# A change to a kernel

A Trainium2 kernel in Tile for eight cores. Each change is traced through the code before it is run; then its result is given, and at the end why.

## The inputs

From the reference program:

~~~python
kernel_name = 'mk_hybrid_d1_jaxref_r8_0e3858'
~~~

The reference program's inputs, by name, type and shape, before any split over the cores:

~~~text
L0_attn_a_hidden_states: bfloat16 [4, 1024, 128]
L0_attn_a_Wq: bfloat16 [128, 128]
L0_attn_a_bq: bfloat16 [128]
L0_attn_a_Wk: bfloat16 [128, 128]
L0_attn_a_bk: bfloat16 [128]
L0_attn_a_Wv: bfloat16 [128, 128]
L0_attn_a_bv: bfloat16 [128]
L0_attn_a_Wo: bfloat16 [128, 128]
L0_attn_a_bo: bfloat16 [128]
L0_attn_b_Wq: bfloat16 [128, 128]
L0_attn_b_bq: bfloat16 [128]
L0_attn_b_Wk: bfloat16 [128, 128]
L0_attn_b_bk: bfloat16 [128]
L0_attn_b_Wv: bfloat16 [128, 128]
L0_attn_b_bv: bfloat16 [128]
L0_attn_b_Wo: bfloat16 [128, 128]
L0_attn_b_bo: bfloat16 [128]
L0_ffn_gate_w: bfloat16 [32, 128]
L0_ffn_gate_bias: bfloat16 [32]
L0_ffn_expert_gate: bfloat16 [32, 64, 128]
L0_ffn_expert_up: bfloat16 [32, 64, 128]
L0_ffn_expert_down: bfloat16 [32, 128, 64]
L0_ffn_shared_gate: bfloat16 [128, 128]
L0_ffn_shared_up: bfloat16 [128, 128]
L0_ffn_shared_down: bfloat16 [128, 128]
~~~

## The kernel

This version passes the check below. Parts that the changes do not touch are left out, as marked.

~~~python
from contextlib import ExitStack
import numpy as np
import ml_dtypes
import concourse.bass as bass
import concourse.tile as tile
from concourse import mybir
from concourse.libnrt import (
    PhysicalAddress,
    get_dma_mask_from_physical,
    logical_to_physical_core_id,
)
from concourse.kernels.custom_comms.operand import DstId, remote_transfer
F32 = mybir.dt.float32
F32R = mybir.dt.float32r
BF16 = mybir.dt.bfloat16
F16 = mybir.dt.float16
I32 = mybir.dt.int32
ACT = mybir.ActivationFunctionType
ALU = mybir.AluOpType
AX = mybir.AxisListType
NC = 8
S, E = 1024, 128
OWN = 512
LH, RH = 25, 9
NK = LH + OWN + RH
QB = 86
NB = 6
SCALE = 8.0 ** -0.5
NEG = -1e30
SAFE = 60.0
def input_shard_spec():
    return {"L0_attn_a_hidden_states": (("core_a", "core_b"), None, None)}
def _block(b):
    nq = min(QB, OWN - QB * b)
    return nq, nq + LH + RH
# ... lines 36 to 48 left out
def _window_table():
    i = (np.arange(2)[:, None, None] * OWN + np.arange(OWN)[None, :, None])
    j = i - LH + np.arange(LH + RH + 1)[None, None, :]
    cs = i // 10 * 10
    ok = ((j >= cs) & (j < np.minimum(cs + 10, S))) | ((j >= i - 25) & (j < cs))
    ok &= (j >= 0) & (j < S)
    return np.where(ok, 0.0, NEG).reshape(2, 8, 64 * (LH + RH + 1)).astype(ml_dtypes.bfloat16)
def _const_f32():
    c = np.zeros((128, 148), np.float32)
    c[:, :128] = np.eye(128)
    for j in range(4):
        c[:, 128 + j] = (np.arange(128) // 8) % 4 == j
    c[:, 132:] = np.arange(128)[:, None] // 8 == np.arange(16)
    return c
def kernel(tc, ins, outs):
# ... lines 64 to 66 left out
    V, A, P, T = nc.vector, nc.scalar, nc.gpsimd, nc.tensor
# ... lines 68 to 73 left out
    with (
        nc.allow_low_precision(reason="fp16/bf16 operands with fp32 accumulation"),
        nc.allow_non_contiguous_dma(reason="small bias loads"),
        tc.tile_pool(name="const", bufs=1) as cp,
        tc.tile_pool(name="work", bufs=2) as wp,
        tc.tile_pool(name="big", bufs=1) as bp,
        tc.tile_pool(name="rot3", bufs=3) as rp,
        tc.tile_pool(name="epool", bufs=5) as ep,
        tc.tile_pool(name="dram", bufs=2, space=bass.MemoryType.DRAM) as dp,
        tc.tile_pool(name="ps_s", bufs=3, space=bass.MemoryType.PSUM) as pss,
        tc.tile_pool(name="ps_m", bufs=1, space=bass.MemoryType.PSUM) as psm,
        tc.tile_pool(name="ps_a", bufs=1, space=bass.MemoryType.PSUM) as psa,
        ExitStack() as ctx,
    ):
        xs = bp.tile([128, OWN], F16, name="xs")
        xr = bp.tile([128, OWN], F16, name="xr")
        gas = [bp.tile([128, 8, 2, E], BF16, name=f"ga{hx}") for hx in range(2)]
        ctx.enter_context(tc.manual_schedule())
        xo = cp.tile([128, 4, E], BF16, name="xo")
# ... lines 93 to 95 left out
        xh = cp.tile([LH + RH, E], BF16, name="xh")
        cf = cp.tile([128, 148], F32, name="cf")
# ... lines 98 to 101 left out
        nhalf = cp.tile([128, 8], F32, name="nhalf")
        V.memset(nhalf[:], -0.5)
        idb = cp.tile([128, 128], BF16, name="idb")
        hblk = cp.tile([128, 16], BF16, name="hblk")
        ones = cp.tile([16, 128], F32, name="ones")
        V.memset(ones[:], 1.0)
        consts = cp.tile([128, 2], F32, name="consts")
# ... lines 109 to 114 left out
        def load_w(eng, k):
            w = cp.tile([g(k).shape[0], 128], BF16, name=k + "_n")
            eng.dma_start(out=w[:], in_=g(k)[:, :])
            wn[k] = w
# ... lines 119 to 121 left out
        mk = cp.tile([128, NB, 128], BF16, name="mk")
# ... lines 123 to 125 left out
        bcol_b = cp.tile([128, 4], BF16, name="bcol_b")
        bcols = ("attn_a_bq", "attn_a_bv", "attn_b_bq", "attn_b_bk")
        nc.sync.dma_start(out=bcol_b[:, 0:1], in_=g(bcols[0])[:].unsqueeze(1))
        brow = cp.tile([128, 3, 128], BF16, name="brow")
        brows = ("attn_a_bo", "attn_b_bo", "attn_b_bv")
        dperm = dp.tile([16, 128, 2, 64], BF16, name="dperm")
# ... lines 132 to 134 left out
        egT = cp.tile([128, 16, 128], BF16, name="egT")
        nc.sync.dma_start_transpose(
            egT[:].rearrange("p e i -> p (e i)"), g("ffn_expert_gate").rearrange("e i h -> (e i) h"))
        euT = cp.tile([128, 16, 128], BF16, name="euT")
        nc.sync.dma_start_transpose(
            euT[:].rearrange("p e i -> p (e i)"), g("ffn_expert_up").rearrange("e i h -> (e i) h"))
        edT = cp.tile([128, 16, 128], BF16, name="edT")
        nc.sync.dma_start_transpose(
            edT[:].rearrange("p e h -> p (e h)"), dperm[:].rearrange("e h s i -> (e h) (s i)"))
        gb_b = cp.tile([128, 32], BF16, name="gb_b")
        def late_loads():
            load_w(nc.gpsimd, small[3])
            nc.gpsimd.dma_start(out=bcol_b[:, 1:2], in_=g(bcols[1])[:].unsqueeze(1))
            nc.gpsimd.dma_start(out=brow[:, 0], in_=g(brows[0])[:].unsqueeze(0).to_broadcast([128, 128]))
            for k in small[4:]:
                load_w(nc.gpsimd, k)
            for i, k in list(enumerate(brows))[1:]:
                nc.gpsimd.dma_start(out=brow[:, i], in_=g(k)[:].unsqueeze(0).to_broadcast([128, 128]))
            nc.gpsimd.dma_start(out=gb_b[:], in_=g("ffn_gate_bias")[:].unsqueeze(0).to_broadcast([128, 32]))
            for i in range(2, 4):
                nc.gpsimd.dma_start(out=bcol_b[:, i:i + 1], in_=g(bcols[i])[:].unsqueeze(1))
        def transpose_w(keys, dts):
            ps = psm.tile([128, 512], F32, name="m")
            pb = ps[:].bitcast(BF16)
            for i, k in enumerate(keys):
                n = g(k).shape[0]
                T.transpose(pb[:, 128 * i:128 * i + n], wn[k][:], idb[:n, :n])
            for i, (k, dt) in enumerate(zip(keys, dts)):
                n = g(k).shape[0]
                w = cp.tile([128, n], dt, name=k)
                V.tensor_copy(w[:], pb[:, 128 * i:128 * i + n])
                wT[k] = w
        def ln_stats(src, n, t):
            st = wp.tile([128, 4, 6], F32, name="ln_st")
            mv = wp.tile([128, 4, 2], F32, name="ln_mv", bufs=4)
            for i in range(t):
                V.bn_stats(st[:n, i], src[:n, i])
            for i in range(t):
                V.bn_aggr(mv[:n, i], st[:n, i])
            rr = wp.tile([128, 4], F32, name="ln_rr", bufs=4)
            P.tensor_scalar(rr[:n, :t], mv[:n, :t, 1], 1e-5, 1.0, ALU.add, ALU.mult)
            P.tensor_tensor(rr[:n, :t], rr[:n, :t], nhalf[:n, :t], ALU.pow)
            return mv, rr
        def ln_apply(dst, src, n, t, mvrr):
            mv, rr = mvrr
            for i in range(t):
                V.tensor_scalar(dst[:n, i], src[:n, i], mv[:n, i, 0:1], rr[:n, i:i + 1],
                                ALU.subtract, ALU.mult)
        def safe_heads(sq_q, sq_k, bank):
# ... lines 184 to 187 left out
            mx = wp.tile([128, 2, 16], F32, name="sh_mx")
# ... lines 189 to 195 left out
            m2 = wp.tile([16, 2], F32, name="sh_m2")
            V.tensor_reduce(m2[:], ps[0:16, 0:256].rearrange("h (a t) -> h a t", a=2), axis=AX.X, op=ALU.max)
            ok = wp.tile([16, 1], F32, name="sh_ok")
            V.tensor_scalar(ok[:], m2[:, 0:1], m2[:, 1:2], SAFE * SAFE, ALU.mult, ALU.is_le)
            yield
            ps = bank()
            T.matmul(ps[:, 0:1], lhsT=ones[:], rhs=ok[:], start=True, stop=True)
            bad = wp.tile([128, 1], I32, name="sh_bad")
            V.tensor_scalar(bad[:], ps[:, 0:1], 15.5, None, ALU.is_lt)
            yield bad
        def when(bad):
            v = P.value_load(bad[0:1, 0:1], min_val=0, max_val=1)
            for arm in tc.Switch({mybir.EngineType.Pool: v}, 2):
                if arm == 1:
                    yield
        def gexp(x):
            P.tensor_tensor(x, consts[:, 0:1].unsqueeze(2).to_broadcast(list(x.shape)), x, ALU.pow)
        def ginv(x):
            P.tensor_tensor(x, x, consts[:, 1:2].to_broadcast(list(x.shape)), ALU.pow)
        def fold(x, n, tmp=None):
            while n > 1:
                h = n // 2
                lo, hi = (x[tuple([slice(None)] * (len(x.shape) - 1) + [sl])] for sl in (slice(0, h), slice(n - h, n)))
                if tmp is not None:
                    d, m = (t[tuple([slice(None)] * (len(x.shape) - 1) + [slice(0, h)])] for t in tmp)
                    P.tensor_tensor(d, lo, hi, ALU.subtract)
                    P.tensor_scalar(m, d, 0.0, None, ALU.is_gt)
                    P.tensor_tensor(lo, lo, m, ALU.mult)
                    P.tensor_scalar(m, d, 0.0, None, ALU.is_le)
                    P.tensor_tensor(hi, hi, m, ALU.mult)
                P.tensor_tensor(lo, lo, hi, ALU.add)
                n -= h
        def strided(a, *dims):
            return bass.AP(a.tensor, a.offset, [a.ap[0], *dims])
        def small_ps():
            return psm.tile([128, 512], F32, name="m")
        def slot_ps():
            return pss.tile([128, 2, 512], F32, name="s")[:, 0]
        def moe_pre(xin, hx, bank=small_ps):
            src = xin[:, 2 * hx:2 * hx + 2]
            st = ln_stats(src, 128, 2)
            yield
            xl = wp.tile([128, 2, E], F32, name="xl_m")
            ln_apply(xl, src, 128, 2, st)
            ps = bank()
            for t in range(2):
                T.transpose(ps[:, 128 * t:128 * t + 128], xl[:, t], ident)
            xT32 = wp.tile([128, 2, 256], F32, name="xT32")[:, 0]
            V.tensor_copy(xT32, ps[:, 0:256])
            xT16 = wp.tile([128, 256], F16, name="xT16")
            A.copy(xT16[:], ps[:, 0:256])
            yield xT16
            pl = bank()
            for t in range(2):
                T.matmul(pl[:, 32 * t:32 * t + 32], lhsT=xT32[:, 128 * t:128 * t + 128], rhs=gw[:],
                         start=True, stop=True, skip_group_check=True)
            th = wp.tile([128, 2, 32], F32, name="th")
            A.activation(th[:].rearrange("p t e -> p (t e)"), pl[:, 0:64], ACT.Tanh, scale=0.5)
            yield
            ch = wp.tile([128, 2, 32], F32, name="ch")
            V.scalar_tensor_tensor(out=ch[:], in0=th[:], scalar=0.5,
                                   in1=gbh[:].unsqueeze(1).to_broadcast([128, 2, 32]), op0=ALU.mult, op1=ALU.add)
            sco = wp.tile([128, 2, 32], F32, name="sco")
            P.tensor_scalar(sco[:], th[:], 0.5, 0.5, ALU.mult, ALU.add)
            mx = wp.tile([128, 2, 4, 8], F32, name="mx")
            for t in range(2):
                for gr in range(4):
                    V.max(mx[:, t, gr], ch[:, t, 8 * gr:8 * gr + 8])
            gs = wp.tile([128, 2, 8], F32, name="gs")
            V.memset(gs[:], -3e38)
            yield
            V.tensor_tensor(gs[:, :, 0:4].unsqueeze(3), mx[:, :, :, 0:1], mx[:, :, :, 1:2], ALU.add)
            gm = wp.tile([128, 2, 8], F32, name="gm")
            for t in range(2):
                V.max(gm[:, t], gs[:, t])
            gsel = wp.tile([128, 2, 4], F32, name="gsel")
            V.tensor_tensor(gsel[:], gs[:, :, 0:4], gm[:, :, 1:2].to_broadcast([128, 2, 4]), ALU.is_ge)
            mkd = wp.tile([128, 2, 32], F32, name="mkd")
            V.tensor_tensor(mkd[:].rearrange("p t (g e) -> p (t g) e", g=4),
                            ch[:].rearrange("p t (g e) -> p (t g) e", g=4),
                            gsel[:].rearrange("p t g -> p (t g)").unsqueeze(2).to_broadcast([128, 8, 8]),
                            ALU.mult)
            m8 = wp.tile([128, 2, 8], F32, name="m8")
            rep = wp.tile([128, 2, 32], F32, name="rep")
# ... lines 280 to 283 left out
            wk = wp.tile([128, 2, 32], F32, name="wk")
            sm = wp.tile([128, 2], F32, name="sm")
            for t in range(2):
                V.scalar_tensor_tensor(out=wk[:, t], in0=rep[:, t], scalar=-1e29, in1=sco[:, t],
                                       op0=ALU.is_lt, op1=ALU.mult, accum_out=sm[:, t:t + 1])
            V.tensor_scalar(sm[:], sm[:], 1e-20, 0.4, ALU.add, ALU.mult)
            V.reciprocal(sm[:], sm[:])
            for t in range(2):
                V.tensor_scalar(wk[:, t], wk[:, t], sm[:, t:t + 1], None, ALU.mult)
            yield
            pw = bank()
            for t in range(2):
                T.transpose(pw[0:32, 128 * t:128 * t + 128], wk[:, t], ident)
            wTs = wp.tile([32, 256], F16, name="wTs")
            V.tensor_copy(wTs[:], pw[0:32, 0:256])
            yield src, xT16, wTs
        def last(gen):
            for r in gen:
                pass
            return r
        def moe_hidden():
            hw = hw_tile()
            return hw[:, 0:17], hw[:, 17:33]
        def hw_tile():
            return wp.tile([128, 33, 256], F16, name="HW")
        def w_dma(wTs, wB):
            wd = dp.tile([32, 256], F16, name="wd")
            nc.sync.dma_start(out=wd[:], in_=wTs[:])
            for h in range(2):
                for s in range(2):
                    (nc.sync, nc.gpsimd)[s].dma_start(
                        out=wB[64 * s:64 * s + 64, 8 * h:8 * h + 8],
                        in_=wd[16 * h:16 * h + 16].rearrange("(e s) t -> s e t", s=2)[s].unsqueeze(0)
                        .to_broadcast([64, 8, 256]))
        def slot_mm(xT16, pp, evac):
            sc = pss.tile([128, 2, 512], F32, name="s")
            n = 2 if pp < 8 else 1
            for kk, (we, ws) in enumerate(((egT, sgT), (euT, suT))):
                for i in range(n):
                    lhsT = we[:, 2 * pp + i] if pp < 8 else ws[:]
                    T.matmul(sc[:, kk, 256 * i:256 * i + 256], lhsT=lhsT, rhs=xT16[:],
                             start=True, stop=True, skip_group_check=True)
            a = wp.tile([128, 512], F16, name="silu", bufs=9)
            A.activation(a[:, 0:256 * n], sc[:, 0, 0:256 * n], ACT.Silu)
            up = sc[:, 1, 0:256 * n]
            if evac:
                ub = wp.tile([128, 512], F16, name="up", bufs=9)
                A.copy(ub[:, 0:256 * n], up)
                up = ub[:, 0:256 * n]
            return a[:, 0:256 * n], up
        def slot_hu(H, pp, au):
            hp = H[:, 2 * pp:2 * pp + au[0].shape[1] // 256].rearrange("p a b -> p (a b)")
            V.tensor_tensor(hp, *au, ALU.mult)
        def moe_mul(eng, H, wB, pp):
            hp = H[:, 2 * pp:2 * pp + 2].rearrange("p a b -> p (a b)")
            eng.tensor_tensor(hp, hp, wB[:, 2 * pp:2 * pp + 2].rearrange("p a b -> p (a b)"), ALU.mult)
        def moe_down(H, acc, prs, last=True):
            for pr in prs:
                for t in range(2):
                    T.matmul(acc[:, 128 * t:128 * t + 128], lhsT=H[:, pr, 128 * t:128 * t + 128],
                             rhs=(edT[:, pr] if pr < 16 else sdT[:]),
                             start=(pr == 16 and t == 0), stop=(last and pr == 15), skip_group_check=True)
        def moe_out(dst, acc, src):
            V.tensor_tensor(dst[:].rearrange("p t e -> p (t e)"), acc[:, 0:256],
                            src.rearrange("p t e -> p (t e)"), ALU.add)
        def step(gen, n=1):
            for _ in range(n):
                r = next(gen, None)
            return r
        xlh = bp.tile([128, 1, E], F32, name="xl_h")
        xl = bp.tile([128, 4, E], F32, name="xl_a")
        st = ln_stats(xo, 128, 4)
        sth = ln_stats(xh[:].unsqueeze(1), LH + RH, 1)
        late_loads()
        V.tensor_copy(idb[:], ident)
        V.tensor_copy(hblk[:], cf[:, 132:148])
        bcol = cp.tile([128, 4], F32, name="bcol")
        bqs = cp.tile([128, 1], F32, name="bqs")
        gbh = cp.tile([128, 32], F32, name="gbh")
# ... lines 363 to 366 left out
        xT = bp.tile([128, NK], F32, name="xT_a")
        pt = pss.tile([128, 2, 512], F32, name="s")
# ... lines 369 to 375 left out
        kT = bp.tile([128, NK], F32R, name="kT_a")
        pk = pss.tile([128, 2, 512], F32, name="s")
# ... lines 378 to 381 left out
        sqk = wp.tile([128, NK], BF16, name="sq_b", bufs=3)
        A.activation(sqk[:], kT[:].bitcast(F32), ACT.Square)
        qm = bp.tile([128, 4, OWN], F32R, name="qm_a")
        pq = pss.tile([128, 2, 512], F32, name="s")
        T.matmul(pq[:, 0], lhsT=wT["attn_a_Wq"][:], rhs=xT[:, LH:LH + OWN], start=True, stop=True)
        q32 = bp.tile([128, 4, E], F32, name="x3")[:].rearrange("p t e -> p (t e)")
# ... lines 388 to 390 left out
        sqq = wp.tile([128, NK], BF16, name="sq_b", bufs=3)
        A.activation(sqq[:, 0:OWN], q32, ACT.Square)
        vb = bp.tile([128, NB, 16, 10], F32R, name="vb_a")
        on = cp.tile([128, NB, 16, 2], F32, name="ones_a")
        vp = bp.tile([128, 8, 4, 160], F16, name="vp")
# ... lines 396 to 398 left out
        pv = pss.tile([128, 2, 512], F32, name="s")
# ... lines 400 to 403 left out
        for b0, b1, i in ((0, 4, 0), (4, 5, 1), (5, 6, 1)):
# ... lines 405 to 408 left out
        oT = bp.tile([128, OWN], F32, name="oT_a")
        pes, os_ = {}, {}
        def keep_warm(ps, n):
            for i in range(n):
                T.matmul(ps[:, i % 2], lhsT=idb[:], rhs=mk[:, 0:4].rearrange("p b k -> p (b k)"),
                         start=True, stop=True, skip_group_check=True)
        def a_qk(b):
            nq, nk = _block(b)
            q0 = QB * b
            pes[b] = wp.tile([128, 4, 4 * QB], F32R, name="pe")
            sc = [pss.tile([128, 2, 512], F32, name="s") for _ in range(2)]
# ... lines 420 to 431 left out
        def a_pv(b, acc=None):
            nq, nk = _block(b)
            if acc is None:
                acc = psa.tile([128, 512], F32, name="a")
            for h in range(16):
                hw = min(16, h + 8)
                T.matmul(acc[:nq, h * 10:hw * 10],
                         lhsT=pes[b][:nk, h // 4, (h % 4) * nq:(h % 4 + 1) * nq],
                         rhs=vb[:nk, b, h:hw, :].rearrange("p h d -> p (h d)"),
                         start=True, stop=True, skip_group_check=True)
            av = acc[:nq, 0:160].rearrange("p (h d) -> p h d", d=10)
            rc = wp.tile([128, 16, 1], F32, name="rc")
            V.reciprocal(rc[:nq], av[:, :, 8:9])
            os_[b] = wp.tile([128, 16, 8], F32, name="o_a")
            V.tensor_tensor(os_[b][:nq], av[:, :, 0:8], rc[:nq].to_broadcast([nq, 16, 8]), ALU.mult)
        def a_tr(b):
            nq, nk = _block(b)
            pt = psm.tile([128, 512], F32, name="m")
            T.transpose(pt[:, 0:nq], os_[b][:nq].rearrange("p h d -> p (h d)"), ident[:nq, :nq])
            V.tensor_scalar(oT[:, QB * b:QB * b + nq], pt[:, 0:nq], bcol[:, 1:2], None, ALU.add)
        def a_exact(bad):
            NW, CK = LH + RH + 1, 64 + LH + RH
            for _ in when(bad):
                qd = dp.tile([128, OWN], F32, name="ax_qd", bufs=1)
                kd = dp.tile([128, NK], F32, name="ax_kd", bufs=1)
                vd = dp.tile([NK, 128], F32, name="ax_vd", bufs=1)
                od = dp.tile([128, OWN], F32, name="ax_od", bufs=1)
# ... lines 459 to 485 left out
                for i0 in (0, 32):
                    def qw(d):
                        return qa[:, 64 * d + i0:64 * d + i0 + 32].unsqueeze(2).to_broadcast([128, 32, NW])
                    def kw(d):
                        return strided(ka[:, CK * d + i0:], (1, 32), (1, NW))
# ... lines 491 to 503 left out
                    ginv(mx)
                    P.tensor_tensor(sc, sc, mx.unsqueeze(2).to_broadcast([128, 32, NW]), ALU.mult)
                    for d in range(8):
                        P.tensor_tensor(tm, sc, strided(va[:, 8 * i0 + d:], (8, 32), (8, NW)), ALU.mult)
                        fold(tm, NW)
                        P.tensor_copy(oa[:, d, i0:i0 + 32].unsqueeze(2), tm[:, :, 0:1])
                for h in range(16):
                    p = slice(8 * h, 8 * h + 8)
                    P.dma_start(out=od[p].rearrange("d (c i) -> c d i", c=8), in_=oa[p])
                P.dma_start(out=oX[:], in_=od[:])
                P.tensor_tensor(oX[:], oX[:], bcol[:, 1:2].to_broadcast([128, OWN]), ALU.add)
        x1 = bp.tile([128, 4, E], F32, name="x1")
        oX = bp.tile([128, OWN], F32, name="x2")
        P.memset(oX[:], 0.0)
        def a_wo(hx):
            c = slice(256 * hx, 256 * hx + 256)
            V.copy_predicated(oT[:, c], bad[:].to_broadcast([128, 256]), oX[:, c])
            ps = psm.tile([128, 512], F32, name="m")
            for t in range(2):
                lhsT = oT[:].rearrange("f (h p t) -> f h t p", h=2, t=2)[:, hx, t]
                T.matmul(ps[:, 128 * t:128 * t + 128], lhsT=lhsT, rhs=wT["attn_a_Wo"][:],
                         start=True, stop=True, skip_group_check=True)
            V.tensor_tensor(x1[:, 2 * hx:2 * hx + 2].rearrange("p t e -> p (t e)"), ps[:, 0:256],
                            xb[:, 2 * hx:2 * hx + 2].rearrange("p t e -> p (t e)"), ALU.add)
        a_qk(0)
        transpose_w(small[3:4], [F32])
        a_qk(1)
        sh = safe_heads([sqq[:, 128 * i:128 * i + 128] for i in range(4)],
                        [sqk[:, c:c + 128] for c in (0, 128, 256, 384, NK - 128)], small_ps)
        step(sh)
        a_pv(0)
        step(sh)
        xb = bp.tile([128, 4, E], F32, name="xb")
        P.tensor_tensor(xb[:], xo[:], brow[:, 0:1].to_broadcast([128, 4, 128]), ALU.add)
        for b in range(2, NB):
            a_qk(b)
            if b == 2:
                V.tensor_copy(bcol[:, 1:4], bcol_b[:, 1:4])
                V.tensor_scalar(bqs[:], bcol[:, 2:3], SCALE, None, ALU.mult)
                V.tensor_scalar(gbh[:], gb_b[:], 0.5, None, ALU.add)
            a_tr(b - 2)
            if b == 5:
                keep_warm(pss.tile([128, 2, 512], F32, name="s"), 4)
                xT0 = step(p0)
            a_pv(b - 1)
            if b == 3:
                transpose_w(small[4:], [F32] + [BF16] * 6 + [F32])
                sgT, suT, sdT, gw = (wT["ffn_" + k] for k in ("shared_gate", "shared_up", "shared_down", "gate_w"))
            if b == 2:
                bad = step(sh)
                a_exact(bad)
            if b == 4:
                a_wo(0)
                p0 = moe_pre(x1, 0)
                step(p0)
        a_pv(NB - 1, slot_ps())
        a_tr(NB - 2)
        step(p0)
        m0 = {8: slot_mm(xT0, 8, True)}
        a_tr(NB - 1)
        a_wo(1)
        m0[0] = slot_mm(xT0, 0, True)
        cc = ctx.enter_context(tc.collective(
            replica_groups=[list(range(NC))], sems=3, shared_outs=[xr[:], gas[0][:], gas[1][:]]))
        x2 = bp.tile([128, 4, E], F32, name="x2")
        x2b = bp.tile([128, 4, E], F32, name="x2b")
        qb = bp.tile([128, 4, OWN], F32, name="qm_a")[:, 0:2].rearrange("p a b -> p (a b)").bitcast(F16)
        qb = qb.rearrange("p (j t) -> p j t", j=4)
        kb = bp.tile([128, NK], F32, name="kT_a")[:, 0:512].bitcast(F16).rearrange("p (s t) -> p s t", s=2)
        qs16 = bp.tile([128, OWN], F16, name="qs_b")
        def b_v(si, t0, n, ps):
            V.tensor_tensor(
                vp[:, 4 * si + t0:4 * si + t0 + n].rearrange("p t g (j c) -> p t (g j) c", c=40)[:, :, :, 0:8],
                ps.rearrange("p (t h d) -> p t h d", t=n, d=8),
                brow[:, 2].rearrange("p (h d) -> p h d", d=8).unsqueeze(1).to_broadcast([128, n, 16, 8]), ALU.add)
        def b_own(hx):
            c = slice(256 * hx, 256 * hx + 256)
            st = ln_stats(x2[:, 2 * hx:2 * hx + 2], 128, 2)
            P.tensor_tensor(x2b[:, 2 * hx:2 * hx + 2], x2[:, 2 * hx:2 * hx + 2],
                            brow[:, 1:2].to_broadcast([128, 2, 128]), ALU.add)
            yield
            xl = wp.tile([128, 2, E], F32, name="xl_m")
            ln_apply(xl, x2[:, 2 * hx:2 * hx + 2], 128, 2, st)
            ps = psm.tile([128, 512], F32, name="m")
            for t in range(2):
                T.transpose(ps[:, 128 * t:128 * t + 128], xl[:, t], ident)
            V.tensor_copy(xs[:, c], ps[:, 0:256])
            yield
            ps = pss.tile([128, 2, 512], F32, name="s")
            T.matmul(ps[:, 0, 0:256], lhsT=wT["attn_b_Wq"][:], rhs=xs[:, c], start=True, stop=True, skip_group_check=True)
            T.matmul(ps[:, 1, 0:256], lhsT=wT["attn_b_Wk"][:], rhs=xs[:, c], start=True, stop=True, skip_group_check=True)
            for t in range(2):
                T.matmul(ps[:, 0, 256 + 128 * t:384 + 128 * t], lhsT=xs[:, c][:, 128 * t:128 * t + 128],
                         rhs=wT["attn_b_Wv"][:], start=True, stop=True, skip_group_check=True)
            q16 = qs16[:, c]
            A.activation(q16, ps[:, 0, 0:256], ACT.Identity, bias=bqs[:], scale=SCALE)
            A.activation(kb[:, 0, c], ps[:, 1, 0:256], ACT.Identity, bias=bcol[:, 3:4])
            for j in range(4):
                V.tensor_scalar(qb[:, j, c], q16, hms[:, j:j + 1], None, ALU.mult)
            b_v(0, 2 * hx, 2, ps[:, 0, 256:512])
            yield
        def moe_both(p0, p1, xT0, m0, x, dst, after0):
            h0, h1 = moe_hidden(), moe_hidden()
            m1 = {}
            def a0(*pps):
                for pp in pps:
                    if pp not in m0:
                        m0[pp] = slot_mm(xT0, pp, True)
            def b0(*pps):
                for pp in pps:
                    slot_hu(h0[0], pp, m0[pp])
            step(p1)
            step(p0)
            a0(1, 2)
            xT1 = step(p1)
            a0(3)
            step(p0)
            step(p1)
            a0(4)
            w_dma(step(p0)[2], h0[1])
            b0(8)
            step(p1)
            a0(5, 6)
            b0(0, 1)
            step(p1)
            b0(2)
            a0(7)
            m1[8] = slot_mm(xT1, 8, True)
            m1[0] = slot_mm(xT1, 0, True)
            w_dma(step(p1)[2], h1[1])
            b0(3, 4, 5, 6, 7)
            for i in range(8):
                if i > 0:
                    m1[i] = slot_mm(xT1, i, i < 4)
                slot_hu(h1[0], (8, *range(8))[i], m1[(8, *range(8))[i]])
                if i < 4:
                    moe_mul(P, *h0, 2 * i)
                if 2 <= i < 6:
                    moe_mul(V, *h0, 2 * i - 3)
            slot_hu(h1[0], 7, m1[7])
            acc = psa.tile([128, 512], F32, name="a")
            moe_down(h0[0], acc, (16, *range(16)))
            for i in range(2):
                moe_mul(P, *h1, i)
                moe_mul(V, *h1, i + 2)
            moe_out(dst[0], acc, x[:, 0:2])
            acc = slot_ps()
            moe_down(h1[0], acc, (16, 4, 5, 6, 7), last=False)
            step(after0)
            for i in range(4, 8):
                moe_mul(V, *h1, i)
            moe_down(h1[0], acc, (8, 9, 10, 11), last=False)
            step(after0)
            moe_down(h1[0], acc, (0, 1, 2, 3, 12, 13, 14, 15))
            moe_out(dst[1], acc, x[:, 2:4])
        o0, o1 = b_own(0), b_own(1)
        moe_both(p0, moe_pre(x1, 1), xT0, m0, x1, (x2[:, 0:2], x2[:, 2:4]), o0)
        step(o1)
        step(o0)
        def send():
            for arm in tc.SwitchCoreId([mybir.EngineType.Pool], n=256):
                dst = logical_to_physical_core_id(arm.logical ^ 1, arm.node_id_4, trn_type="TRN2")
                pa = PhysicalAddress.from_phys(dst)
                mask = get_dma_mask_from_physical(arm.pa.phys, dst)
                cc.remote_dma_fused([remote_transfer(
                    dst_ids=[DstId(rid=pa.rid, pnc=pa.pnc)], dma_engine_mask=mask,
                    remote_sem=cc.sems[0].sem, src=xs[:], dst=xr[:])])
                cc.wait_inc(cc.sems[0], bin(mask).count("1"), acquire=[xr[:]])
        def kv_partner():
            ps = pss.tile([128, 2, 512], F32, name="s")
            T.matmul(ps[:, 0], lhsT=wT["attn_b_Wk"][:], rhs=xr[:], start=True, stop=True)
            for t in range(4):
                T.matmul(ps[:, 1, 128 * t:128 * t + 128], lhsT=xr[:, 128 * t:128 * t + 128],
                         rhs=wT["attn_b_Wv"][:], start=True, stop=True, skip_group_check=True)
            A.activation(kb[:, 1], ps[:, 0], ACT.Identity, bias=bcol[:, 3:4])
            b_v(1, 0, 4, ps[:, 1])
        units = [(qh, kt) for qh in range(2) for kt in range(8)]
        NU = len(units)
        es, ss, dns, pns, oaccs = {}, {}, {}, {}, {}
        x3 = bp.tile([128, 4, E], F32, name="x3")
        def b_scores(qh, kt, p):
            si, t = kt // 4, kt % 4
            sc = [pss.tile([128, 2, 512], F32, name="s") for _ in range(2)]
            for jx in range(2):
                for gg in range(4):
                    T.matmul(sc[gg // 2][:, gg % 2, 256 * jx:256 * jx + 256],
                             lhsT=kb[32 * gg:32 * gg + 32, si, 128 * t:128 * t + 128],
                             rhs=qb[32 * gg:32 * gg + 32, 2 * p + jx, 256 * qh:256 * qh + 256],
                             start=True, stop=True, skip_group_check=True)
            return sc
        def b_pv(acc, pn, kt):
            for j in range(4):
                for gg in range(4):
                    T.matmul(acc[32 * gg:32 * gg + 32, 0:256],
                             lhsT=vp[:, kt, gg, 32 * j:32 * j + 32], rhs=pn[:, j // 2, gg // 2, gg % 2, j % 2],
                             start=(kt == 0 and j == 0), stop=(kt == 7 and j == 3), skip_group_check=True)
        def b_exact(bad):
            for _ in when(bad):
                qd = dp.tile([128, OWN], F16, name="bx_qd", bufs=1)
                kd = dp.tile([32, 128, 32], F16, name="bx_kd", bufs=1)
                vd = dp.tile([S, 128], F16, name="bx_vd", bufs=1)
                od = dp.tile([128, OWN], F32, name="bx_od", bufs=1)
                P.dma_start(out=qd[:], in_=qs16[:])
                for si in range(2):
                    P.dma_start(out=kd[16 * si:16 * si + 16].rearrange("c f j -> f c j"),
                                in_=kb[:, si].rearrange("f (c j) -> f c j", j=32))
                for t in range(8):
                    P.dma_start(out=vd[128 * t:128 * t + 128].rearrange("k (h d) -> k h d", d=8),
                                in_=vp[:, t].rearrange("k g (j c) -> k (g j) c", c=40)[:, :, 0:8])
                qt = wp.tile([128, 4, 128], F16, name="silu", bufs=9)
                o = bp.tile([128, 4, E], F32, name="xb")
# ... lines 715 to 721 left out
                sc = wp.tile([128, 4, 4 * QB], F32R, name="pe")[:].rearrange("p a b -> p (a b)").bitcast(F32)[:, 0:1024]
# ... lines 723 to 730 left out
                for c in range(32):
# ... lines 732 to 735 left out
                    for t0 in (0, 2):
# ... lines 737 to 749 left out
                        P.tensor_copy(tm2, tm[:, :, 0:1])
                        P.tensor_tensor(tm, sc, tm2.to_broadcast([128, 2, 16, 32]), ALU.mult)
                        P.tensor_copy(sj.rearrange("p t j h -> p t h j"), tm)
                        for t in range(2):
                            for j in range(0, 32, 8):
                                P.tensor_tensor(
                                    p_jf[:, j:j + 8].rearrange("p j (h d) -> p (j h) d", d=8),
                                    vc[:, 128 * j:128 * j + 1024].rearrange("p (x d) -> p x d", d=8),
                                    sj[:, t, j:j + 8].rearrange("p j h -> p (j h)").unsqueeze(2)
                                    .to_broadcast([128, 128, 8]), ALU.mult)
                            fold(p_jf.rearrange("p j f -> p f j"), 32)
                            P.tensor_tensor(o[:, t0 + t], o[:, t0 + t], p_jf[:, 0], ALU.add)
                for f in range(0, 128, 16):
                    for t in range(4):
# ... lines 764 to 766 left out
        def qk(m):
            qh, kt = units[m // 2]
            p = m % 2
            if p == 0:
                es[m // 2] = ep.tile([128, 2, 2, 2, 2, 256], BF16, name="e")
            sc = b_scores(qh, kt, p)
            for gp in range(2):
                A.activation(es[m // 2][:, p, gp].rearrange("p i j q -> p i (j q)"), sc[gp][:], ACT.Exp)
        def den(m):
            n, p = m // 2, m % 2
            if p == 0:
                dns[n] = dbank[:, 256 * (n % 2):256 * (n % 2) + 256]
            for i in range(8):
                gp, gi, jx = i // 4, i // 2 % 2, i % 2
                T.matmul(dns[n], lhsT=idb[:], rhs=es[n][:, p, gp, gi, jx],
                         start=(p == 0 and i == 0), stop=(p == 1 and i == 7))
            if p == 1:
                rcp = rp.tile([128, 256], BF16, name="rcp")
                dsb = rp.tile([128, 256], F32, name="dsb")
                V.tensor_copy(dsb[:], dns[n])
                V.reciprocal(rcp[:], dsb[:])
                pns[n] = es[n][:].bitcast(F16)
                for u in range(4):
                    dst = pns[n][:, u // 2, u % 2].rearrange("p i j q -> p (i j) q")
                    src = es[n][:, u // 2, u % 2].rearrange("p i j q -> p (i j) q")
                    share = {2: ((V, 0, 2), (P, 2, 4)), 3: ((P, 0, 4),)}
                    share = {SWITCH_UNIT: {}, NU - 1: {3: ((V, 0, 2), (P, 2, 4))}}.get(n, share)
                    for eng, lo, hi in share.get(u, ((V, 0, 4),)):
                        eng.tensor_tensor(dst[:, lo:hi], src[:, lo:hi],
                                          rcp[:].unsqueeze(1).to_broadcast([128, hi - lo, 256]), ALU.mult)
        def pv(n):
            qh, kt = units[n]
            if kt == 0:
                oaccs[qh] = psa.tile([128, 512], F32, name="a")
            b_pv(oaccs[qh], pns[n], kt)
            if kt == 7:
                obs[qh] = wp.tile([128, 256], F32, name="ob")
                V.tensor_copy(obs[qh][:], oaccs[qh][:, 0:256])
        obs = {}
        def pick(qh):
            V.copy_predicated(obs[qh][:], bad[:].to_broadcast([128, 256]), obX[:, 256 * qh:256 * qh + 256])
        def wo(qh):
            ps = slot_ps()
            for t in range(2):
                T.matmul(ps[:, 128 * t:128 * t + 128], lhsT=obs[qh][:, 128 * t:128 * t + 128],
                         rhs=wT["attn_b_Wo"][:], start=True, stop=True, skip_group_check=True)
            V.tensor_tensor(x3[:, 2 * qh:2 * qh + 2].rearrange("p t e -> p (t e)"), ps[:, 0:256],
                            x2b[:, 2 * qh:2 * qh + 2].rearrange("p t e -> p (t e)"), ALU.add)
        SWITCH_UNIT = 8
        sqs = []
        def square(eng, src):
            sq = wp.tile([128, NK], BF16, name="sq_b", bufs=3)
            if eng is A:
                A.activation(sq[:, 0:OWN], src, ACT.Square)
            else:
                eng.tensor_tensor(sq[:, 0:OWN], src, src, ALU.mult)
            sqs.append([sq[:, 128 * i:128 * i + 128] for i in range(4)])
        obX = bp.tile([128, OWN], F32, name="oT_a")
        qk(0)
        step(o1)
        dbank = psm.tile([128, 512], F32, name="m")
        for m in range(2 * NU):
            if m == 0:
                step(o1)
                send()
                square(P, qs16[:])
                square(P, kb[:, 0])
            if m == 7:
                kv_partner()
            if m + 1 < 2 * NU:
                qk(m + 1)
            if m % 2 == 1 and m >= 7:
                pv(m // 2 - 3)
            if m >= 1:
                den(m - 1)
            if m == 7:
                P.memset(obX[:], 0.0)
            if m == 8:
                square(A, kb[:, 1])
            if m == 11:
                sh = safe_heads(sqs[0], sqs[1] + sqs[2], slot_ps)
            if m in (11, 13, 15):
                bad = step(sh)
            if m == 2 * SWITCH_UNIT + 2:
                b_exact(bad)
            if m == 23:
                pick(0)
            if m == 26:
                wo(0)
                p0 = moe_pre(x3, 0, slot_ps)
            if m == 27:
                step(p0)
            if m == 31:
                xT0 = step(p0)
        den(2 * NU - 1)
        pv(NU - 3)
        m0 = {8: slot_mm(xT0, 8, True)}
        step(p0)
        m0[0] = slot_mm(xT0, 0, True)
        pv(NU - 2)
        m0[1] = slot_mm(xT0, 1, True)
        m0[2] = slot_mm(xT0, 2, True)
        pv(NU - 1)
        pick(1)
        wo(1)
        ov = out.rearrange("b (c h p t) e -> p (b c) h (t e)", c=2, h=2, t=2)
        ys = [bp.tile([128, 2, E], BF16, name=f"y{hx}") for hx in range(2)]
        def gather(hx):
            return cc.remote_dma_broadcast_einops(gas[hx][:], ys[hx][:], remote_sem=cc.sems[1 + hx],
                                                  repeat="R p t e -> S p R t e")
        def store(hx, inc):
            cc.wait_inc(cc.sems[1 + hx], inc, acquire=[gas[hx][:]])
            nc.sync.dma_start(out=ov[:, :, hx], in_=gas[hx][:].rearrange("p r t e -> p r (t e)"))
        def after():
            incs.append(gather(0))
            yield
        incs = []
        moe_both(p0, moe_pre(x3, 1, slot_ps), xT0, m0, x3, ys, after())
        incs.append(gather(1))
        store(0, incs[0])
        store(1, incs[1])
~~~

## The check

Each version is built for the chip and then run in the instruction-level simulator with its race detector on. The run must end, and the outputs must be finite and agree with the reference within bounds. A version can fail by a data race, a semaphore race, a deadlock, NaN or inf, wrong values, a read of memory that it has not written, or a refusal by the build. The simulator fills memory that was never written with NaN and refuses most reads of bytes that still belong to an earlier tile. Tile gives a tile its slot at its first write; tiles of one tag take their slots in the order in which the code first writes them, while other ready work may be reordered; a deadlock over slots is found when the kernel is built.

## Change 1, to the kernel above

~~~diff
--- before.py
+++ after.py
@@ -237,6 +237,7 @@
             yield
             xl = wp.tile([128, 2, E], F32, name="xl_m")
             ln_apply(xl, src, 128, 2, st)
+            yield
             ps = bank()
             for t in range(2):
                 T.transpose(ps[:, 128 * t:128 * t + 128], xl[:, t], ident)
@@ -311,7 +312,7 @@
             nc.sync.dma_start(out=wd[:], in_=wTs[:])
             for h in range(2):
                 for s in range(2):
-                    (nc.sync, nc.gpsimd)[s].dma_start(
+                    nc.sync.dma_start(
                         out=wB[64 * s:64 * s + 64, 8 * h:8 * h + 8],
                         in_=wd[16 * h:16 * h + 16].rearrange("(e s) t -> s e t", s=2)[s].unsqueeze(0)
                         .to_broadcast([64, 8, 256]))
@@ -544,7 +545,7 @@
             a_tr(b - 2)
             if b == 5:
                 keep_warm(pss.tile([128, 2, 512], F32, name="s"), 4)
-                xT0 = step(p0)
+                xT0 = step(p0, 2)
             a_pv(b - 1)
             if b == 3:
                 transpose_w(small[4:], [F32] + [BF16] * 6 + [F32])
@@ -576,7 +577,7 @@
                 vp[:, 4 * si + t0:4 * si + t0 + n].rearrange("p t g (j c) -> p t (g j) c", c=40)[:, :, :, 0:8],
                 ps.rearrange("p (t h d) -> p t h d", t=n, d=8),
                 brow[:, 2].rearrange("p (h d) -> p h d", d=8).unsqueeze(1).to_broadcast([128, n, 16, 8]), ALU.add)
-        def b_own(hx):
+        def b_own(hx, bank):
             c = slice(256 * hx, 256 * hx + 256)
             st = ln_stats(x2[:, 2 * hx:2 * hx + 2], 128, 2)
             P.tensor_tensor(x2b[:, 2 * hx:2 * hx + 2], x2[:, 2 * hx:2 * hx + 2],
@@ -584,7 +585,7 @@
             yield
             xl = wp.tile([128, 2, E], F32, name="xl_m")
             ln_apply(xl, x2[:, 2 * hx:2 * hx + 2], 128, 2, st)
-            ps = psm.tile([128, 512], F32, name="m")
+            ps = bank()
             for t in range(2):
                 T.transpose(ps[:, 128 * t:128 * t + 128], xl[:, t], ident)
             V.tensor_copy(xs[:, c], ps[:, 0:256])
@@ -602,64 +603,75 @@
                 V.tensor_scalar(qb[:, j, c], q16, hms[:, j:j + 1], None, ALU.mult)
             b_v(0, 2 * hx, 2, ps[:, 0, 256:512])
             yield
-        def moe_both(p0, p1, xT0, m0, x, dst, after0):
-            h0, h1 = moe_hidden(), moe_hidden()
-            m1 = {}
+        def moe_both(p0, p1, h0, xT0, m0, x, dst, after0):
+            routed = p0 is None
+            p0 = iter(()) if routed else p0
+            h1 = moe_hidden()
+            m1, done = {}, set()
             def a0(*pps):
                 for pp in pps:
                     if pp not in m0:
                         m0[pp] = slot_mm(xT0, pp, True)
             def b0(*pps):
                 for pp in pps:
-                    slot_hu(h0[0], pp, m0[pp])
+                    if pp not in done:
+                        done.add(pp)
+                        slot_hu(h0[0], pp, m0[pp])
+            def a1(*pps):
+                for pp in pps:
+                    m1[pp] = slot_mm(xT1, pp, pp < 4 or pp == 8)
+            def b1(*pps):
+                for pp in pps:
+                    slot_hu(h1[0], pp, m1[pp])
             step(p1)
             step(p0)
             a0(1, 2)
-            xT1 = step(p1)
+            if routed:
+                b0(8, 0, 1)
+            xT1 = step(p1, 2)
             a0(3)
             step(p0)
             step(p1)
-            a0(4)
-            w_dma(step(p0)[2], h0[1])
+            a0(4, 5)
+            if not routed:
+                w_dma(step(p0)[2], h0[1])
             b0(8)
             step(p1)
-            a0(5, 6)
+            a0(6)
             b0(0, 1)
             step(p1)
             b0(2)
             a0(7)
-            m1[8] = slot_mm(xT1, 8, True)
-            m1[0] = slot_mm(xT1, 0, True)
+            a1(8, 0, 1)
             w_dma(step(p1)[2], h1[1])
+            for i in range(3):
+                moe_mul(P, *h0, i)
             b0(3, 4, 5, 6, 7)
-            for i in range(8):
-                if i > 0:
-                    m1[i] = slot_mm(xT1, i, i < 4)
-                slot_hu(h1[0], (8, *range(8))[i], m1[(8, *range(8))[i]])
-                if i < 4:
-                    moe_mul(P, *h0, 2 * i)
-                if 2 <= i < 6:
-                    moe_mul(V, *h0, 2 * i - 3)
-            slot_hu(h1[0], 7, m1[7])
+            a1(2, 3, 4)
+            for i in range(3, 8):
+                moe_mul(V, *h0, i)
             acc = psa.tile([128, 512], F32, name="a")
             moe_down(h0[0], acc, (16, *range(16)))
-            for i in range(2):
+            b1(8, 0, 1)
+            moe_out(dst[0], acc, x[:, 0:2])
+            step(after0)
+            a1(5)
+            b1(2, 3)
+            a1(6)
+            step(after0)
+            b1(4, 5)
+            a1(7)
+            for i in range(3):
                 moe_mul(P, *h1, i)
-                moe_mul(V, *h1, i + 2)
-            moe_out(dst[0], acc, x[:, 0:2])
-            acc = slot_ps()
-            moe_down(h1[0], acc, (16, 4, 5, 6, 7), last=False)
             step(after0)
-            for i in range(4, 8):
+            b1(6, 7)
+            step(after0)
+            acc = psa.tile([128, 512], F32, name="a")
+            for i in range(3, 8):
                 moe_mul(V, *h1, i)
-            moe_down(h1[0], acc, (8, 9, 10, 11), last=False)
-            step(after0)
-            moe_down(h1[0], acc, (0, 1, 2, 3, 12, 13, 14, 15))
+            moe_down(h1[0], acc, (16, 0, 1, 2, 3, 6, 7, 8, 9, 10, 11, 4, 5, 12, 13, 14, 15))
             moe_out(dst[1], acc, x[:, 2:4])
-        o0, o1 = b_own(0), b_own(1)
-        moe_both(p0, moe_pre(x1, 1), xT0, m0, x1, (x2[:, 0:2], x2[:, 2:4]), o0)
-        step(o1)
-        step(o0)
+        o0, o1 = b_own(0, small_ps), b_own(1, lambda: psa.tile([128, 512], F32, name="a"))
         def send():
             for arm in tc.SwitchCoreId([mybir.EngineType.Pool], n=256):
                 dst = logical_to_physical_core_id(arm.logical ^ 1, arm.node_id_4, trn_type="TRN2")
@@ -679,7 +691,7 @@
             b_v(1, 0, 4, ps[:, 1])
         units = [(qh, kt) for qh in range(2) for kt in range(8)]
         NU = len(units)
-        es, ss, dns, pns, oaccs = {}, {}, {}, {}, {}
+        es, dns, rcps, pns, oaccs = {}, {}, {}, {}, {}
         x3 = bp.tile([128, 4, E], F32, name="x3")
         def b_scores(qh, kt, p):
             si, t = kt // 4, kt % 4
@@ -785,15 +797,18 @@
                 dsb = rp.tile([128, 256], F32, name="dsb")
                 V.tensor_copy(dsb[:], dns[n])
                 V.reciprocal(rcp[:], dsb[:])
-                pns[n] = es[n][:].bitcast(F16)
-                for u in range(4):
-                    dst = pns[n][:, u // 2, u % 2].rearrange("p i j q -> p (i j) q")
-                    src = es[n][:, u // 2, u % 2].rearrange("p i j q -> p (i j) q")
-                    share = {2: ((V, 0, 2), (P, 2, 4)), 3: ((P, 0, 4),)}
-                    share = {SWITCH_UNIT: {}, NU - 1: {3: ((V, 0, 2), (P, 2, 4))}}.get(n, share)
-                    for eng, lo, hi in share.get(u, ((V, 0, 4),)):
-                        eng.tensor_tensor(dst[:, lo:hi], src[:, lo:hi],
-                                          rcp[:].unsqueeze(1).to_broadcast([128, hi - lo, 256]), ALU.mult)
+                rcps[n] = rcp
+        def norm(n):
+            pns[n] = es[n][:].bitcast(F16)
+            rcp = rcps[n]
+            for u in range(4):
+                dst = pns[n][:, u // 2, u % 2].rearrange("p i j q -> p (i j) q")
+                src = es[n][:, u // 2, u % 2].rearrange("p i j q -> p (i j) q")
+                share = {2: ((V, 0, 2), (P, 2, 4)), 3: ((P, 0, 4),)}
+                share = {SWITCH_UNIT: {}, NU - 1: {3: ((P, 0, 4),)}}.get(n, share)
+                for eng, lo, hi in share.get(u, ((V, 0, 4),)):
+                    eng.tensor_tensor(dst[:, lo:hi], src[:, lo:hi],
+                                      rcp[:].unsqueeze(1).to_broadcast([128, hi - lo, 256]), ALU.mult)
         def pv(n):
             qh, kt = units[n]
             if kt == 0:
@@ -821,24 +836,34 @@
             else:
                 eng.tensor_tensor(sq[:, 0:OWN], src, src, ALU.mult)
             sqs.append([sq[:, 128 * i:128 * i + 128] for i in range(4)])
+        def after1():
+            for _ in range(3):
+                step(o0)
+                yield
+            qk(0)
+            yield
+        moe_both(p0, moe_pre(x1, 1), moe_hidden(), xT0, m0, x1, (x2[:, 0:2], x2[:, 2:4]), after1())
         obX = bp.tile([128, OWN], F32, name="oT_a")
-        qk(0)
-        step(o1)
         dbank = psm.tile([128, 512], F32, name="m")
         for m in range(2 * NU):
             if m == 0:
                 step(o1)
-                send()
-                square(P, qs16[:])
-                square(P, kb[:, 0])
             if m == 7:
                 kv_partner()
             if m + 1 < 2 * NU:
                 qk(m + 1)
+            if m in (1, 2):
+                step(o1)
+            if m == 2:
+                send()
+                square(P, qs16[:])
+                square(P, kb[:, 0])
             if m % 2 == 1 and m >= 7:
                 pv(m // 2 - 3)
             if m >= 1:
                 den(m - 1)
+                if m % 2 == 0 and m < 30:
+                    norm(m // 2 - 1)
             if m == 7:
                 P.memset(obX[:], 0.0)
             if m == 8:
@@ -849,26 +874,39 @@
                 bad = step(sh)
             if m == 2 * SWITCH_UNIT + 2:
                 b_exact(bad)
-            if m == 23:
+            if m == 22:
                 pick(0)
-            if m == 26:
+            if m == 24:
                 wo(0)
-                p0 = moe_pre(x3, 0, slot_ps)
+                p0 = moe_pre(x3, 0, lambda: bank0[0]())
+            if m == 25:
+                step(p0)
             if m == 27:
                 step(p0)
-            if m == 31:
+            if m == 29:
+                bank0 = [slot_ps]
                 xT0 = step(p0)
         den(2 * NU - 1)
+        norm(NU - 2)
+        norm(NU - 1)
+        m0 = {8: slot_mm(xT0, 8, True)}
         pv(NU - 3)
-        m0 = {8: slot_mm(xT0, 8, True)}
         step(p0)
         m0[0] = slot_mm(xT0, 0, True)
+        m0[1] = slot_mm(xT0, 1, True)
         pv(NU - 2)
-        m0[1] = slot_mm(xT0, 1, True)
-        m0[2] = slot_mm(xT0, 2, True)
+        step(p0)
+        for i in (2, 3):
+            m0[i] = slot_mm(xT0, i, True)
         pv(NU - 1)
+        for i in (4, 5):
+            m0[i] = slot_mm(xT0, i, True)
         pick(1)
         wo(1)
+        step(p0)
+        bank0[0] = small_ps
+        hid = moe_hidden()
+        w_dma(step(p0)[2], hid[1])
         ov = out.rearrange("b (c h p t) e -> p (b c) h (t e)", c=2, h=2, t=2)
         ys = [bp.tile([128, 2, E], BF16, name=f"y{hx}") for hx in range(2)]
         def gather(hx):
@@ -881,7 +919,7 @@
             incs.append(gather(0))
             yield
         incs = []
-        moe_both(p0, moe_pre(x3, 1, slot_ps), xT0, m0, x3, ys, after())
+        moe_both(None, moe_pre(x3, 1), hid, xT0, m0, x3, ys, after())
         incs.append(gather(1))
         store(0, incs[0])
         store(1, incs[1])
~~~

### Trace

1. Diff, in order.
- `moe_pre`: a `yield` added after `ln_apply`; it touches `xl_m` (2 slots) and makes seven stages.
- `w_dma`: all four broadcasts are now on `nc.sync`; `wd`, `wB`.
- `b == 5`: `step(p0, 2)`.
- `b_own(hx, bank)`: transposes go to `m` (hx 0) or `a` (hx 1).
- `moe_both`: takes `h0`, allows `p0=None`, reorders; second `acc` moves from `s` to `a`. Tags `silu`, `up`, `s`, `a`, `m`, `HW`.
- `norm` split out of `den`; `rcps` added, `ss` removed.
- `after1`: three steps of `o0`, then `qk(0)`.
- Main loop: `o1` stages at m=0,1,2, `send` at m=2, `pick(0)` at 22, `wo(0)` at 24, `p0` at 25/27/29.
- Tail: more `m0` early, `bank0`, `hid`; second `moe_both` called with `None`.

2. Generator stages. `moe_pre` now yields 1 stats, 2 `xl`, 3 `xT16`, 4 `th`, 5 `gs`, 6 `wk`, 7 the tuple. Layer 1 `p0`: b=4 gives 1; `step(p0, 2)` gives 3, so `xT0` is `xT16`; the step after the loop gives 4; inside `moe_both` it reaches 5, 6, then `step(p0)[2]` is 7, a tuple. `p1`: 1, then `step(p1, 2)` = 3 for `xT1`, then 4, 5, 6, and `step(p1)[2]` = 7. The counts match.

3. Layer 2 `p0`: created at m=24, 1 at m=25, 2 at m=27, 3 at m=29. Is `bank0` defined when the lambda calls it? The first `bank()` is in stage 3, and `bank0 = [slot_ps]` is the line before. Stage 4 follows `m0[8]`, 5 follows `pv(NU - 2)`, 6 follows `wo(1)`, 7 is `w_dma(step(p0)[2], hid[1])`, with `pw` in `m`. `dbank` held that slot; its last reader is `V.tensor_copy(dsb[:], dns[n])` of `den(31)`, already issued. Inside `moe_both`, `iter(())` returns None at both plain steps, and the indexed step is under `if not routed`.

4. `w_dma` on `nc.sync`. Operands are F16 to F16, so no cast; the Trainium skill's DMA page ties cast and accumulate to the GpSimd path, and these are plain copies. The same page says two DMAs on one queue are not ordered for a read of written bytes. The read of `wd` after its write is therefore ordered by Tile's tracked wait on a DRAM-pool tile, not by the queue. The four destinations are disjoint: 64 partitions by 8 columns each.

5. `silu` and `up`, 9 slots. Layer 1 allocates m0 in the order 8,0,1,2,3,4,5,6,7, filling nine. `a1(8, 0, 1)` needs the slots of m0[8], m0[0], m0[1]; `b0(8)` and `b0(0, 1)` precede it. `a1(2, 3, 4)` needs m0[2..4]; `b0(2)` and `b0(3, 4, 5, 6, 7)` precede it. a1(5..7) likewise. Layer 2: 8,0..5 exist on entry, `b0(8, 0, 1)` runs early, `a0(6)` and `a0(7)` complete nine, and `done` stops repeats of `slot_hu`. No waiting on a later reader.

6. Could unevacuated `up` in `s` (3 slots) deadlock? `pp < 4 or pp == 8` leaves m1[4..7] in PSUM. a1(4) takes X, a1(5) Y, a1(6) Z: all three held. The next step is `o0` stage 2, whose bank is `small_ps`, not `s`; in layer 2 it is an exhausted generator. `b1(4, 5)` then frees X and Y. a1(7) takes X; `o0` stage 3 takes Y and reads it out in its own stage. `b1(6, 7)` frees Z and X, and `qk(0)` needs two tiles. It closes, because `qk(0)` is the fourth step, after `b1(6, 7)`.

7. `a` (one slot). Layer 1: first `acc` is read by `moe_out(dst[0], ...)` before the second `acc` is first written; that is read by the last `moe_out`; `o1` transposes at m=1 and copies to `xs`; `oaccs[0]` is first written by `pv(0)` at m=7. Layer 2: `oaccs[1]` is copied to `obs[1]` in `pv(15)` before the first `acc`. The chain is sequential.

8. Accumulation. The second list is 16,0,1,2,3,6..11,4,5,12..15: seventeen entries, 16 first, 15 last. `start` on 16, t=0 clears the bank's bits; t=1 then overwrites, as the Trainium skill's PSUM page states for a clear bit. Multiplies: P takes 0..2 and V 3..7 in both halves, each pair once and after its `slot_hu`; for h1, `b1(8, 0, 1)` and `b1(2, 3)` precede P's, and `b1(6, 7)` precedes V's. `wB` is filled by `w_dma` earlier.

9. Does an early `qk` read unwritten `kb` or `qb`? `qk(0)` follows `o0` stage 3, which writes columns 0..255 of `kb[:, 0]` and `qb`. qk(1..3), issued by m=2, use kt 0 and 1, keys 0..255, queries 0..255. qk(4), kt=2, is issued at m=3, after `o1` stage 3 at m=2. Query half 1 is used from qk(16). `vp` for kt=2 is read by pv(2) at m=11.

10. `send` at m=2 comes after `o1` stage 2 (m=1) has written the second half of `xs`, and after stage 3 has written `qs16` and `kb` for `square`. Does Pool's wait stop the other core? Each core issues its remote DMA before its wait, and no data used before `send` comes from the partner. `kv_partner` at m=7 reads `xr` through `acquire=[xr[:]]`.

11. `norm`. At even m from 2 to 28, `den(m-1)` finishes n=m/2-1 and `norm(n)` follows: n 0..13. After the loop, `den(31)`, `norm(14)`, `norm(15)`. pv(12) is at m=31, then 13, 14, 15; all have `pns`. `rcp` has three slots, with at most 14 and 15 pending. `e` has five: es[n] is first written at m=2n-1, and pv(n-5) was issued at m=2n-3.

12. `pick(0)` at m=22: `obs[0]` comes from pv(7) at m=21, `obX` from the memset at m=7 and `b_exact` at m=18. `wo(0)` at 24 writes `x3[:, 0:2]` before the stats at 25. `o0` stage 1 reads `x2[:, 0:2]` after `moe_out(dst[0], ...)`; `o1` stage 1 is after `moe_both`.

13. `HW`, two slots: `h0` then `h1` in layer 1, `hid` then `h1` in layer 2, every earlier reader already issued. Parts of `b_exact`, `moe_pre` and `safe_heads` are left out; the order of their calls relative to first writes of shared tags is kept.

14. `after()` now gathers right after `ys[0]` is written; later steps return None. `incs` has `incs[0]` before `store(0)`; `gather(1)` follows the final `moe_out`. The semaphores are separate per half.

15. Weighing: no fault was found. The riskiest new access is the triple hold of `s` by m1[4..6], closed by `b1(4, 5)` before `a1(7)` and by `o0` stage 2 using `small_ps`. Next is early `qk` on half-filled `kb`, closed by `if m in (1, 2): step(o1)` ahead of qk(4). The forecast is a pass.

Verdict before the run: it passes the check (chance of passing: 86 in 100).

### Result

The version passed the check.

## Why change 1 passed

A near version deadlocked:

~~~text
concourse.bass_interp.DeadlockException: Deadlock detected!
Tile s_1403 (needed by I-1404, InstMatmult from kernel.py::594) is waiting for a slot of tag 's' (without tag= or offset=, a tile's tag is its name) of pool 'ps_s' (bufs=3); all of that tag's slots are held by s_1369, s_1378, s_1393.
If the tiles on a line above must be live at the same time, raise bufs= for their tag or give some of them another tag.
Core 0, ins I-1405, InstMatmult from kernel.py::595 deadlocked waiting for instruction I-1404, InstMatmult from kernel.py::594 to start in instruction I-1405
[cut]
~~~

From that version to this one:

~~~diff
--- before.py
+++ after.py
@@ -660,10 +660,10 @@
             a1(6)
             step(after0)
-            b1(4)
+            b1(4, 5)
             a1(7)
             for i in range(3):
                 moe_mul(P, *h1, i)
             step(after0)
-            b1(5, 6, 7)
+            b1(6, 7)
             step(after0)
             acc = psa.tile([128, 512], F32, name="a")
~~~

The place most easily broken is tag `s`, which has three slots. `pp < 4 or pp == 8` leaves m1[4] to m1[7] unevacuated, so each holds its `s` tile until its `slot_hu` reads `up`. After `a1(4)`, `a1(5)` and `a1(6)`, all three slots are held. Here `b1(4, 5)` comes before any further `s` tile and frees two: `a1(7)` takes one, and the following `step(after0)`, which is `o0` stage 3, takes the other for its Wq, Wk and Wv products.

The near version wrote `b1(4)` there. One slot came free, `a1(7)` took it, and 5, 6 and 7 held all three when stage 3 asked for a tile. The only release, `b1(5, 6, 7)`, stood after that step. Stage 3's vector work (`V.tensor_scalar` on `qb`, and `b_v`) is traced ahead of those multiplies and needs the missing tile. The message reports exactly this shortage: a matmul needing `s_1403`, all slots of `s` held by three tiles. Line 594, counted from the diff's hunk headers, is stage 3's Wq product in `b_own`. The gaps between the tile numbers (9, 15 and 10) equal the tiles and instructions that the code makes from m1[5] to m1[6], to m1[7] and to stage 3's tile, so the holders are m1[5] to m1[7].

The rule, from the message and the settled slot order: under `tc.manual_schedule()`, a new tile of a tag must not precede, in code order, the reads that free its slot when work that needs the new tile is traced ahead of those reads on their engine.

On a chip. No chip run of this version is shown, and a pass in the simulator leaves that open.

The trace in hindsight. The forecast was right. Step 6 decided it: it found the triple hold and closed it with `b1(4, 5)`, and the near run confirms that place.

Step 10 is false at "Does Pool's wait stop the other core? Each core issues its remote DMA before its wait": `cc.wait_inc` there executes nothing on Pool; later accesses to `xr`, first in `kv_partner`, wait for the count.

Step 13's claim that the order around left-out calls "is kept" is false for `moe_pre`: in layer 2 its first bank tile moves from m=31 to m=29, so that `s` tile is now first written before those of `qk(31)`. The rest of the claim rests partly on lines of `b_exact`, `moe_pre` and `safe_heads` that are not printed. The pass shows that this order brought no slot deadlock at the build; it does not show that the order is kept.

To carry over. When a change interleaves producers whose results stay in a small PSUM tag with another stage using that tag, count the held slots at each first write and check that enough releasing reads come earlier in the code.
